# A change to a kernel

A Trainium2 kernel in Tile. Each change is traced through the code before it is run; then its result is given, and at the end why.

## The inputs

From the reference program:

~~~python
kernel_name = 'mk_adj_preln_d2_adj_512_3d8471'
def setup_inputs(seed: int = 0):
    np.random.seed(seed)
    _w = jnp.asarray
    def _rec_inputs():
        import jax
        import jax.numpy as jnp
        _gk = jax.random.key(seed)
        x = -0.0003929 + 0.9999 * jax.random.normal(jax.random.fold_in(_gk, 1), (64, 256, 512), jnp.float32)
        _a = jax.random.bernoulli(jax.random.fold_in(_gk, 2), 0.0625, (256, 256))
        _a = jnp.logical_or(_a, jnp.swapaxes(_a, -1, -2))
        _a = jnp.logical_or(_a, jnp.eye(256, dtype=bool))
        _af = _a.astype(jnp.float32)
        _af = _af * jax.random.uniform(jax.random.fold_in(_gk, 3), (256, 256), jnp.float32, 0.05, 1)
        adj = _af
        return x, adj
    x, adj = _rec_inputs()
    def _L0_gnn_setup():
        import jax, jax.numpy as jnp
        import numpy as np
        B, N, D, O = (8, 4096, 512, 512)
        key = jax.random.key(seed)
        k1, k2, k3, k4 = jax.random.split(key, 4)
        x = jax.random.normal(k1, (B, N, D), dtype=jnp.float32)
        adj = jax.random.uniform(k2, (N, N), dtype=jnp.float32)
        weight = jax.random.normal(k3, (D, O), dtype=jnp.float32) * 0.02
        bias = jax.random.normal(k4, (O,), dtype=jnp.float32) * 0.02
        return {'x': x, 'adj': adj, 'weight': weight, 'bias': bias}
    _L0_gnn_all = _L0_gnn_setup()
    _L0_gnn_in = {k: v for k, v in _L0_gnn_all.items() if k in ('weight', 'bias', )}
    del _L0_gnn_all
    def _L1_gnn_setup():
        import jax, jax.numpy as jnp
        import numpy as np
        B, N, D, H = (4, 2048, 512, 8)
        HD = D // H
        key = jax.random.key(seed)
        ks = jax.random.split(key, 10)
        x = jax.random.normal(ks[0], (B, N, D), dtype=jnp.float32)
        adj = (jax.random.uniform(ks[1], (N, N)) < 0.1).astype(jnp.float32)
        s = 1.0 / np.sqrt(D)
        Wq = jax.random.normal(ks[2], (D, D), dtype=jnp.float32) * s
        Wk = jax.random.normal(ks[3], (D, D), dtype=jnp.float32) * s
        Wv = jax.random.normal(ks[4], (D, D), dtype=jnp.float32) * s
        Wo = jax.random.normal(ks[5], (D, D), dtype=jnp.float32) * s
        bq = jnp.zeros((D,), jnp.float32)
        bk = jnp.zeros((D,), jnp.float32)
        bv = jnp.zeros((D,), jnp.float32)
        bo = jnp.zeros((D,), jnp.float32)
        return {'x': x, 'adj': adj, 'Wq': Wq, 'bq': bq, 'Wk': Wk, 'bk': bk, 'Wv': Wv, 'bv': bv, 'Wo': Wo, 'bo': bo}
    _L1_gnn_all = _L1_gnn_setup()
    _L1_gnn_in = {k: v for k, v in _L1_gnn_all.items() if k in ('Wq', 'bq', 'Wk', 'bk', 'Wv', 'bv', 'Wo', 'bo', )}
    del _L1_gnn_all
    return {
        "x": x,
        "adj": adj,
        "L0_gnn_weight": _L0_gnn_in["weight"],
        "L0_gnn_bias": _L0_gnn_in["bias"],
        "L1_gnn_Wq": _L1_gnn_in["Wq"],
        "L1_gnn_bq": _L1_gnn_in["bq"],
        "L1_gnn_Wk": _L1_gnn_in["Wk"],
        "L1_gnn_bk": _L1_gnn_in["bk"],
        "L1_gnn_Wv": _L1_gnn_in["Wv"],
        "L1_gnn_bv": _L1_gnn_in["bv"],
        "L1_gnn_Wo": _L1_gnn_in["Wo"],
        "L1_gnn_bo": _L1_gnn_in["bo"],
    }
~~~

## The kernel

This version passes the check below. Parts that the changes do not touch are left out, as marked.

~~~python
from contextlib import ExitStack
import concourse.bass as bass
import concourse.tile as tile
from concourse import mybir
from concourse.masks import make_identity
from concourse._compat import with_exitstack
F32 = mybir.dt.float32
I32 = mybir.dt.int32
AF = mybir.ActivationFunctionType
ALU = mybir.AluOpType
AX = mybir.AxisListType
P = 128
EPS = 1e-5
SCALE = 1.0 / 8.0
MASKED = -1000000000.0
BOUND = 1.0e22
def load_weight(nc, pool, w, name):
    t = pool.tile([P, w.shape[0] // P, w.shape[1]], F32, name=name)
    nc.sync.dma_start(t, w.rearrange("(c p) o -> p c o", p=P))
    return t
def load_row(queue, pool, b, name):
    t = pool.tile([P, b.shape[0]], F32, name=name)
    queue.dma_start(t, bass.AP(tensor=b.tensor, offset=b.offset, ap=[[0, P], [1, b.shape[0]]]))
    return t
def load_column(nc, pool, b, name):
    t = pool.tile([P, b.shape[0] // P], F32, name=name)
    nc.sync.dma_start(t, b.rearrange("(c p) -> p c", p=P))
    return t
def moments(nc, pool, mv, t, src, name):
    st = pool.tile([P, nc.vector.BN_STATS_DIM], F32, tag="st", name=f"st_{name}_{t}")
    nc.vector.bn_stats(st, src)
    nc.vector.bn_aggr(mv[:, t, :], st)
def norm_scales(nc, pool, mhalf, mv, name):
    n = mv.shape[1]
    rs = pool.tile([P, n], F32, tag="rs", name=f"rs_{name}")
    nb = pool.tile([P, n], F32, tag="nb", name=f"nb_{name}")
    nc.gpsimd.tensor_scalar(rs, mv[:, :, 1], EPS, None, op0=ALU.add)
    nc.gpsimd.tensor_tensor(rs, rs, mhalf[:, :n], op=ALU.pow)
    nc.gpsimd.tensor_scalar(nb, mv[:, :, 0], -1.0, None, op0=ALU.mult)
    nc.gpsimd.tensor_tensor(nb, nb, rs, op=ALU.mult)
    return rs, nb
def general_path(tc, x, adj, w0, b0, wq, bq, wk, bk, wv, bv, wo, bo, out):
    nc = tc.nc
    B, N, D = x.shape
    H, HD = 8, D // 8
    DC, NT, HP = D // P, N // P, H // 2
    with ExitStack() as ctx:
        const = ctx.enter_context(tc.tile_pool(name="g_const", bufs=1))
        act = ctx.enter_context(tc.tile_pool(name="g_act", bufs=1))
        att = ctx.enter_context(tc.tile_pool(name="g_att", bufs=2))
        small = ctx.enter_context(tc.tile_pool(name="g_small", bufs=2))
        psum = ctx.enter_context(tc.tile_pool(name="g_psum", bufs=1, space=bass.MemoryType.PSUM))
        adj_sb = const.tile([P, NT, N], F32, name="g_adj")
# ... lines 54 to 64 left out
        ident = const.tile([P, P], F32, name="g_ident")
        make_identity(nc, ident)
        mhalf = const.tile([P, NT], F32, name="g_mhalf")
        nc.vector.memset(mhalf, -0.5)
        adjT = const.tile([P, NT, N], F32, name="g_adjT")
        pa = psum.tile([P, NT, N], F32, tag="mm", name="g_pa", bufs=2)
# ... lines 71 to 74 left out
        mask = const.tile([P, NT, N], F32, name="g_mask")
# ... lines 76 to 78 left out
        def body(i):
            xt = act.tile([P, NT, D], F32, name="g_xt")
            nc.sync.dma_start(xt, x[bass.ds(i, 1)].rearrange("b (t p) d -> p (b t) d", p=P))
            mv = small.tile([P, NT, 2], F32, name="g_mv0")
# ... lines 83 to 85 left out
            h = act.tile([P, NT, D], F32, name="g_h")
            for t in range(NT):
                nc.scalar.activation(h[:, t, :], xt[:, t, :], AF.Relu, bias=nb[:, t:t + 1], scale=rs[:, t:t + 1])
            nc.gpsimd.tensor_tensor(xt, xt, b0_r[:, None, :].to_broadcast([P, NT, D]), op=ALU.add)
            yT = act.tile([P, DC, N], F32, name="g_yT")
            for d in range(DC):
                ps = psum.tile([P, N], F32, tag="mm", name=f"g_py{d}", bufs=2)
# ... lines 93 to 96 left out
            x1 = act.tile([P, NT, D], F32, name="g_x1")
            mv = small.tile([P, NT, 2], F32, name="g_mv1")
            for t in range(NT):
                ps = psum.tile([P, D], F32, tag="mm", name=f"g_pw{t}", bufs=2)
# ... lines 101 to 106 left out
            h1T = act.tile([P, DC, N], F32, name="g_h1T")
            for t in range(NT):
                h1 = act.tile([P, D], F32, name="g_h1")
                nc.scalar.activation(h1, x1[:, t, :], AF.Relu, bias=nb[:, t:t + 1], scale=rs[:, t:t + 1])
                ps = psum.tile([P, DC, P], F32, tag="mm", name=f"g_ph{t}", bufs=2)
                for d in range(DC):
                    nc.tensor.transpose(ps[:, d, :], h1[:, d * P:(d + 1) * P], ident)
                nc.vector.tensor_copy(h1T[:, :, t * P:(t + 1) * P], ps)
            nc.gpsimd.tensor_tensor(x1, x1, bo_r[:, None, :].to_broadcast([P, NT, D]), op=ALU.add)
            qk = []
            for w, bias, n in ((wq_sb, bq_c, "q"), (wk_sb, bk_c, "k")):
                o = act.tile([P, HP, N], F32, name=f"g_{n}T")
                for m in range(HP):
                    ps = psum.tile([P, N], F32, tag="mm", name=f"g_p{n}{m}", bufs=2)
# ... lines 121 to 125 left out
            v = act.tile([P, NT, D], F32, name="g_v")
            for t in range(NT):
                ps = psum.tile([P, D], F32, tag="mm", name=f"g_pv{t}", bufs=2)
# ... lines 129 to 132 left out
            oT = act.tile([P, HP, N], F32, name="g_oT")
            for hp in range(HP):
                ps = psum.tile([P, 2, NT * N], F32, tag="sc", name=f"g_sc{hp}")
# ... lines 136 to 140 left out
                a = att.tile([P, 2 * NT, N], F32, tag="a", name=f"g_a{hp}")
                nc.vector.scalar_tensor_tensor(a.rearrange("p (j t) m -> p j (t m)", j=2), ps, SCALE, mask_b,
                                               op0=ALU.mult, op1=ALU.add)
                nmax = small.tile([P, 2 * NT], F32, name="g_nmax")
                nc.vector.tensor_reduce(nmax, a, AX.X, ALU.max, negate=True)
                den = small.tile([P, 2 * NT], F32, name="g_den")
# ... lines 147 to 149 left out
                rden = small.tile([P, 2 * NT], F32, name="g_rden")
                nc.vector.reciprocal(rden, den)
                for i4 in range(2 * NT):
                    nc.gpsimd.tensor_scalar(a[:, i4, :], a[:, i4, :], rden[:, i4:i4 + 1], None, op0=ALU.mult)
                po = psum.tile([P, N], F32, tag="po", name=f"g_po{hp}")
                aT = att.tile([P, 2, NT, N], F32, tag="aT", name=f"g_aT{hp}")
                for j in range(2):
                    ps = psum.tile([P, NT, N], F32, tag="mm", name=f"g_tr{hp}{j}", bufs=2)
# ... lines 158 to 166 left out
            for t in range(NT):
                ps = psum.tile([P, D], F32, tag="mm", name=f"g_pp{t}", bufs=2)
# ... lines 169 to 192 left out
):
    nc = tc.nc
    B, N, D = x.shape
    H, HD = 8, D // 8
    DC = D // P
    NT = N // P
    GB = 2
    T = GB * NT
    GN = GB * N
    NG = B // GB
    HQ = 2
    HF = D // 2
    assert (N, D, HD, GN) == (256, 512, 64, 512)
    keep = ctx.enter_context(tc.tile_pool(name="keep", bufs=1))
    stats = keep.tile([P, 2, NG * HQ], F32, name="stats")
    flag = keep.tile([1, 1], I32, name="flag")
    main = ExitStack()
    const = main.enter_context(tc.tile_pool(name="const", bufs=1))
    dram = main.enter_context(tc.tile_pool(name="between", bufs=1, space=bass.MemoryType.DRAM))
    xpool = main.enter_context(tc.tile_pool(name="x", bufs=4))
    act = main.enter_context(tc.tile_pool(name="act", bufs=1))
    tmp = main.enter_context(tc.tile_pool(name="tmp", bufs=3))
    small = main.enter_context(tc.tile_pool(name="small", bufs=4))
    psum = main.enter_context(tc.tile_pool(name="psum", bufs=1, space=bass.MemoryType.PSUM))
    main.enter_context(tc.manual_schedule())
    free_banks, bank_of, whole = list(range(8)), {}, [False] * 8
    def bank(shape, name, seed=None):
        i = next(i for i in free_banks if seed is None or whole[i])
        free_banks.remove(i)
        t = psum.tile(shape, F32, tag=f"bank{i}", name=name)
        bank_of[id(t)] = (i, t)
        if seed is not None:
            nc.scalar.copy(t, seed[:, None, :].to_broadcast(shape))
        return t
    def give(t, all_written=True):
        i = bank_of.pop(id(t))[0]
        free_banks.append(i)
        whole[i] = all_written
    clock, later, entered = [0], [], [0]
    def after(delay, fn, *args):
        entered[0] += 1
        later.append((clock[0] + delay, entered[0], fn, args))
    def tick():
        clock[0] += 1
        due = sorted((e for e in later if e[0] <= clock[0]), key=lambda e: e[:2])
        later[:] = [e for e in later if e[0] > clock[0]]
        for _, _, fn, args in due:
            fn(*args)
    X, H0, Q, K, V, OT = {}, {}, {}, {}, {}, {}
    NI = P // 32
    def by_block(dram_k, i):
        return dram_k.rearrange("(i t b) d -> i b t d", i=NI, t=NT)[i]
    def blocks_of(xt, i, k):
        return xt[32 * i:32 * i + 32, k * NT:(k + 1) * NT, :]
    def load(g):
        X[g] = xpool.tile([P, T, D], F32, tag="x", name=f"x_{g}")
        for k in range(GB):
            for i in range(NI):
                nc.sync.dma_start(blocks_of(X[g], i, k), by_block(x[g * GB + k], i))
    def quarter(xt, i, k):
        return xt[:, k * NT:(k + 1) * NT, i * HF:(i + 1) * HF]
    X1 = [dram.tile([GB, N, D], F32, name=f"residual_{g}") for g in range(NG)]
    HT = [dram.tile([P, DC, NI, GB, N // NI], F32, name=f"hidden_{g}") for g in range(NG)]
    load(0)
    adj_r = tmp.tile([P, NT, N], F32, tag="u", name="adj_r")
# ... lines 258 to 261 left out
    ident = const.tile([P, P], F32, name="ident")
    make_identity(nc, ident)
    mhalf = const.tile([P, T], F32, name="mhalf")
    nc.vector.memset(mhalf, -0.5)
    ones = const.tile([P, HD], F32, name="ones")
    nc.vector.memset(ones, 1.0)
    adjT = const.tile([P, NT, N], F32, name="adjT")
    def turn_adjacency():
        adj_p = tmp.tile([P, NT, N], F32, tag="u", name="adj_p")
        for u in range(NT):
            nc.vector.tensor_copy(adj_p[:, u, :].rearrange("p (t i b) -> p i t b", i=NI, t=NT),
                                  adj_r[:, u, :].rearrange("p (i t b) -> p i t b", i=NI, t=NT))
        pa = bank([P, NT, N], "pa")
        for t in range(NT):
            for u in range(NT):
                nc.tensor.transpose(pa[:, t, u * P:(u + 1) * P],
                                    adj_p[:, u, t * P:(t + 1) * P], ident)
        nc.vector.tensor_copy(adjT, pa)
        give(pa, False)
    maskT = const.tile([P, NT, N], F32, name="maskT")
    maskT_f = maskT.rearrange("p k n -> p (k n)")
    top = const.tile([P, N], F32, name="top")
    top_b = top[:, None, :].to_broadcast([P, 2 * NT, N])
    def masks():
        adj_sb = tmp.tile([P, NT, N], F32, tag="u", name="adj_sb")
# ... lines 287 to 301 left out
        rowmax = small.tile([P, NT], F32, tag="rowmax", name="rowmax", bufs=1)
        nc.vector.tensor_reduce(rowmax, adj_sb, AX.X, ALU.max)
        spread = tmp.tile([P, NT, P], F32, tag="u", name="spread")
# ... lines 305 to 312 left out
    def load_layer1(n):
        w, bias = {"q": (wq, bq), "k": (wk, bk), "v": (wv, bv), "o": (wo, bo)}[n]
        if n in "qk":
            L1[n] = load_weight(nc, const, w, f"w{n}_sb"), load_column(nc, const, bias, f"b{n}_c")
        elif n == "v":
            L1[n] = load_weight(nc, const, w, "wv_sb"), None
        else:
            bv_c = const.tile([P, DC], F32, name="bv_c")
            wo_sb = const.tile([P, DC, D], F32, name="wo_sb")
# ... lines 322 to 328 left out
    def out_bias():
        wo_sb, bo_r, bv_c = L1["o"]
        bvb = tmp.tile([P, DC, P], F32, tag="u", name="bvb")
        nc.vector.tensor_copy(bvb, bv_c[:, :, None].to_broadcast([P, DC, P]))
        yield
        ps = bank([P, D], "pbo")
        for d in range(DC):
            nc.tensor.matmul(ps, bvb[:, d, :], wo_sb[:, d, :], start=(d == 0), stop=(d == DC - 1))
        nc.vector.tensor_tensor(bo_r, ps, bo_r, op=ALU.add)
        give(ps)
        split_bias(bo_r)
    W = {}
    def weight_sums(eng, w, n, spread=None):
        def part(i, j):
            return w[:, 2 * j:2 * j + 2, i * HF:(i + 1) * HF]
        s = {m: const.tile([P, 2, HF], F32, name=f"w{n}_{m}") for m in ("s1", "s2", "s4")}
        ops = ((s["s1"], part(1, 0), part(1, 1), ALU.add), (s["s2"], s["s1"], part(0, 0), ALU.subtract),
               (part(1, 0), part(0, 0), part(1, 0), ALU.subtract), (s["s4"], part(0, 1), s["s2"], ALU.subtract))
        for i, (o, p, q, op) in enumerate(ops):
            todo = lambda o=o, p=p, q=q, op=op: eng.tensor_tensor(o, p, q, op=op)
            if spread is None:
                todo()
            else:
                after(spread[i], todo)
        W[n] = dict(s, a11=part(0, 0), a12=part(0, 1), a22=part(1, 1), s3=part(1, 0))
    class Halves:
        def __init__(self, name, tokens, which):
            self.tokens = tokens
            self.t = {n: act.tile([P, 2, N], F32, tag=f"{n}{which}", name=f"{n}_{name}")
                      for n in ("t1", "t2", "t3", "t4")}
        def operand(self, n, c=slice(0, 2)):
            if n[0] == "t":
                return self.t[n][:, c, :]
            j, k = int(n[1]) - 1, int(n[2]) - 1
            return self.tokens[k][:, 2 * j:2 * j + 2, :][:, c, :]
        def sums(self, eng, which=("t1", "t2", "t3", "t4"), c=slice(0, 2)):
            args = {"t1": ("b12", "b11"), "t2": ("b22", "t1"), "t3": ("b22", "b12"), "t4": ("b21", "t2")}
            for n in which:
                p, q = args[n]
                eng.tensor_tensor(self.t[n][:, c, :], self.operand(p, c), self.operand(q, c), op=ALU.subtract)
    def product(ps, s, a, halves, b, by_token, start=True, stop=True):
        for m in range(2):
            for c in range(2):
                w, y = s[a][:, c, :], halves.operand(b, c)
                lhs, rhs = (y[:, m * P:(m + 1) * P], w) if by_token else (w[:, m * P:(m + 1) * P], y)
                nc.tensor.matmul(ps[:, m, :], lhs, rhs, start=(start and m + c == 0), stop=(c == 1),
                                 skip_group_check=True)
    def project(s, halves, by_token, name, place, first, done=None, seeds=()):
        def put(ps, i, k):
            first(place(i, k), ps, i)
        def more(ps, i, k):
            o = place(i, k)
            add(o, ps, o)
        def complete(i, k):
            if done:
                done(i, k)
        pa, pc = seeds or (bank([P, 2, N], f"{name}a"), None)
        product(pa, s, "a11", halves, "b11", by_token, start=not seeds, stop=False)
        put(pa, 0, 0)
# ... lines 388 to 393 left out
        yield
        product(pa, s, "s2", halves, "t2", by_token, start=False, stop=False)
        put(pa, 1, 0)
        yield
        pc = pc or bank([P, 2, N], f"{name}c")
        product(pc, s, "s3", halves, "t3", by_token, start=not seeds, stop=False)
        put(pc, 1, 1)
        yield
        product(pa, s, "s1", halves, "t1", by_token, start=False, stop=False)
        more(pa, 1, 1)
        complete(1, 1)
        yield
        product(pc, s, "a22", halves, "t4", by_token, start=False)
        more(pc, 1, 0)
        give(pc)
# ... lines 409 to 415 left out
    ONCE = {"a12": "b21", "a22": "t4", "s4": "b22"}
    FIRST2 = 2
    W2, spare = {}, []
    def block_sums(n):
        todo = []
        for a in ONCE:
            w = W[n][a]
            def part(i, j):
                return w[:, j, i * P:(i + 1) * P]
            s1, s2, s4 = (spare.pop(0) for _ in range(3))
            W2[n, a] = dict(a11=part(0, 0), a12=part(0, 1), a22=part(1, 1), s1=s1, s2=s2, s3=part(1, 0), s4=s4)
            for o, p, q, op in ((s1, part(1, 0), part(1, 1), ALU.add), (s2, s1, part(0, 0), ALU.subtract),
                                (part(1, 0), part(0, 0), part(1, 0), ALU.subtract), (s4, part(0, 1), s2, ALU.subtract)):
                todo.append((nc.gpsimd.tensor_tensor, o, p, q, op))
        return todo
    class Blocks:
        def __init__(self, x, t):
            self.x, self.t = x, t
        def operand(self, n):
            if n[0] == "t":
                return self.t[..., {"t1": 0, "t3": 1, "t2": 2, "t4": 3}[n], :]
            return self.x[..., int(n[1]) - 1, int(n[2]) - 1, :]
        def sums(self, eng):
            t, op = self.t, ALU.subtract
            eng.tensor_tensor(t[..., 0:2, :], self.x[..., :, 1, :], self.x[..., 0, :, :], op=op)
            eng.tensor_tensor(t[..., 2, :], self.operand("b22"), t[..., 0, :], op=op)
            eng.tensor_tensor(t[..., 3, :], self.operand("b21"), t[..., 2, :], op=op)
    def project2(n, halves, blocks, by_token, name, place, first, done=None, seeds=(), add_up=False):
        s = W[n]
        def part(t, i, k):
            m, h = (k, i) if by_token else (i, k)
            t = t if m is None else t[:, m:m + 1, :]
            return t.rearrange("p m (h j) -> p (m h) j", j=P) if h is None else t[:, :, h * P:(h + 1) * P]
        class Inner:
            def __init__(self, a, i, k, own, shared):
                self.w, self.x, self.own, self.shared = W2[n, a], blocks[ONCE[a]], own, shared
                self.sum, self.r = shared[:, 0:1, :], shared[:, 1:2, :]
                self.o = place(i, k)
            def mm(self, o, a, b, start=False):
                lhs, rhs = self.w[a], self.x.operand(b)
                if by_token:
                    lhs, rhs = rhs, lhs
                nc.tensor.matmul(o[:, 0, :], lhs, rhs, start=start, stop=True, skip_group_check=True)
            def begin(self, src, i, k):
                first(part(self.o, i, k), src, 0, None if by_token else i)
            def add(self, src, i, k):
                o = part(self.o, i, k)
                add(o, src if src.shape[1] == o.shape[1] else src.to_broadcast([P, o.shape[1], P]), o)
            def u1(self):
                self.mm(self.sum, "a11", "b11", True)
            def only(self, *quarters, fresh=False):
                for q in quarters:
                    a, b = {(0, 0): ("a12", "b21"), (0, 1): ("s4", "b22"), (1, 0): ("a22", "t4")}[q]
                    self.mm(part(self.own, *q), a, b, fresh)
                    fresh = False
            def u2(self):
                self.mm(self.sum, "s2", "t2")
            def s3t3(self):
                self.mm(self.r, "s3", "t3")
            def u3(self):
                self.mm(self.sum, "s1", "t1")
        def put(ps, i, k):
            first(place(i, k), ps, i)
        def more(ps, i, k):
            o = place(i, k)
            add(o, ps, o)
        def complete(i, k):
            if done:
                done(i, k)
        pa, pc = seeds or (bank([P, 2, N], f"{name}a"), None)
        product(pa, s, "a11", halves, "b11", by_token, start=not seeds, stop=False)
        put(pa, 0, 0)
        yield
        pc = pc or bank([P, 2, N], f"{name}c")
        product(pc, s, "s3", halves, "t3", by_token, start=not seeds, stop=False)
        put(pc, 1, 1)
        yield
        product(pa, s, "s2", halves, "t2", by_token, start=False, stop=False)
        put(pa, 1, 0)
        yield
# ... lines 496 to 500 left out
        for p in inner:
            if p is not p3 or add_up:
                p.add(p.sum, 0, 0)
            else:
# ... lines 505 to 511 left out
        yield
        product(pa, s, "s1", halves, "t1", by_token, start=False, stop=False)
        more(pa, 1, 1)
        complete(1, 1)
        yield
        for p in inner:
            p.u2()
            p.s3t3()
            if p is not p3 or add_up:
                p.add(p.sum, 1, 0)
                p.add(p.r, 1, None)
# ... lines 523 to 544 left out
    def add(o, ps, u):
        nc.vector.tensor_tensor(o, ps, u, op=ALU.add)
    def add_to(o, ps, i):
        add(o, ps, o)
    def split_bias(row):
        nc.vector.tensor_tensor(row[:, HF:], row[:, HF:], row[:, :HF], op=ALU.subtract)
    def seeded(row, name):
        return tuple(bank([P, 2, N], f"{name}{b}", seed=row[:, h * HF:(h + 1) * HF]) for h, b in enumerate("ac"))
    def ready(g, moments_at, scales_at, relus_at, batches=1):
        xt = X[g]
        mv = small.tile([P, T, 2], F32, tag="mv", name=f"mv0_{g}")
        n = T // batches
        h = []
        def scales(i):
            h.append(norm_scales(nc, small, mhalf, mv[:, i * n:(i + 1) * n, :], f"0_{g}_{i}"))
            if i == 0:
                H0[g] = act.tile([P, T, D], F32, tag="h", name=f"h_{g}", bufs=2)
        def relu(t):
            rs, nb = h[t // n]
            nc.scalar.activation(H0[g][:, t, :], xt[:, t, :], AF.Relu,
                                 bias=nb[:, t % n:t % n + 1], scale=rs[:, t % n:t % n + 1])
        for t in range(T):
            after(moments_at[t], moments, nc, small, mv, t, xt[:, t, :], f"0_{g}")
            if (t + 1) % n == 0:
                after(scales_at[t // n], scales, t // n)
            after(relus_at[t], relu, t)
    Y, YH, HS, AT = {}, {}, {}, {}
    def begin_y(g):
        yT = Y[g] = act.tile([P, DC, GN], F32, tag=f"yT{g % 2}", name=f"yT_{g}")
        YH[g] = Halves(f"y_{g}", [yT[:, :, k * N:(k + 1) * N] for k in range(GB)], (g + 1) % 2)
        return yT
    def first_adjacency():
        yT, h = begin_y(0), H0.pop(0)
        pss = {}
        def part(d, b):
            if d not in pss:
                pss[d] = bank([P, GN], f"py_{d}")
            for k in range(NT):
                nc.tensor.matmul(pss[d][:, b * N:(b + 1) * N], h[:, b * NT + k, d * P:(d + 1) * P],
                                 adjT[:, k, :], start=(b + k == 0), stop=(k == NT - 1), skip_group_check=True)
        for d in range(DC):
            part(d, 0)
        for d in range(DC):
# ... lines 588 to 590 left out
            give(ps)
            YH[0].sums(nc.gpsimd, ("t1",) if d < 2 else ("t2",), d % 2)
            if d == 3:
                YH[0].sums(nc.gpsimd, ("t3", "t4"))
            yield
    def adjacency_sums():
        def block(j, k):
            return adjT[:, j - 1, (k - 1) * P:k * P]
        t = act.tile([P, 4, P], F32, tag="t24o", name="adjT_t")
        AT.update(b11=block(1, 1), b21=block(2, 1), b22=block(2, 2), t1=t[:, 0, :], t2=t[:, 1, :], t3=t[:, 2, :],
                  t4=t[:, 3, :])
        for o, p, q in (("t1", block(1, 2), block(1, 1)), ("t2", block(2, 2), AT["t1"]),
                        ("t3", block(2, 2), block(1, 2)), ("t4", block(2, 1), AT["t2"])):
            nc.gpsimd.tensor_tensor(AT[o], p, q, op=ALU.subtract)
    def feature_sums(g):
        def block(i, j):
            return H0[g].rearrange("p (b j) d -> p b j d", b=GB)[:, :, j - 1, (i - 1) * HF:i * HF]
        s12 = act.tile([P, 2, GB, HF], F32, tag="t2", name=f"hs12_{g}")
        s4 = act.tile([P, GB, HF], F32, tag="t24", name=f"hs4_{g}")
        HS[g] = dict(a11=block(1, 1), a12=block(1, 2), a22=block(2, 2), s1=s12[:, 0], s2=s12[:, 1], s3=block(2, 1), s4=s4)
        for o, p, q, op in ((s12[:, 0], block(2, 1), block(2, 2), ALU.add), (s12[:, 1], s12[:, 0], block(1, 1), ALU.subtract),
                            (block(2, 1), block(1, 1), block(2, 1), ALU.subtract)):
            nc.gpsimd.tensor_tensor(o, p, q, op=op)
    def last_feature_sum(g):
        nc.gpsimd.tensor_tensor(HS[g]["s4"], HS[g]["a12"], HS[g]["s2"], op=ALU.subtract)
    def adjacency(g):
        yT = begin_y(g)
        H0.pop(g)
        def place(i, k):
            return yT[:, 2 * i:2 * i + 2, :].rearrange("p c (b k n) -> p c b k n", b=GB, k=NT)[:, :, :, k, :]
        def product(ps, a, b, start=True):
            for c in range(2):
                for m in range(GB):
                    nc.tensor.matmul(ps[:, c, m, :], HS[g][a][:, m, c * P:(c + 1) * P], AT[b],
                                     start=(start and c + m == 0), stop=True, skip_group_check=True)
        def new(n):
            return bank([P, 2, GB, P], f"py_{g}{n}")
        def more(ps, i, k):
            o = place(i, k)
            add(o, ps, o)
        pa = new("a")
        product(pa, "a11", "b11")
        nc.scalar.copy(place(0, 0), pa)
        yield
        pc = new("c")
        product(pc, "s3", "t3")
        nc.scalar.copy(place(1, 1), pc)
        yield
        product(pa, "s2", "t2", False)
        nc.scalar.copy(place(1, 0), pa)
        yield
        pb = new("b")
        product(pb, "a12", "b21")
        more(pb, 0, 0)
        give(pb)
        yield
        product(pa, "s1", "t1", False)
        more(pa, 1, 1)
        yield
        product(pc, "a22", "t4", False)
        more(pc, 1, 0)
        give(pc)
        yield
        product(pa, "s4", "b22", False)
        nc.scalar.copy(place(0, 1), pa)
        give(pa)
        after(1, YH[g].sums, nc.gpsimd, ("t1", "t2"))
        after(3, YH[g].sums, nc.gpsimd, ("t3", "t4"))
        yield
    def layer0(g, seeds):
        xt, halves = X.pop(g), YH.pop(g)
        mv = small.tile([P, T, 2], F32, tag="mv", name=f"mv1_{g}")
        h1 = act.tile([P, T, D], F32, tag="h1", name=f"h1_{g}")
        r = act.tile([P, DC * NI, GB, NT, 32], F32, tag="r", name=f"r_{g}")
        done = []
        def relu(k, rs, nb):
            for t in range(NT):
                nc.scalar.activation(h1[:, k * NT + t, :], xt[:, k * NT + t, :], AF.Relu,
                                     bias=nb[:, t:t + 1], scale=rs[:, t:t + 1])
        def turn(k):
            for t in range(NT):
                nc.vector.transpose(r[:, :, k, t, :], h1[:, k * NT + t, :].rearrange("p (j b) -> p j b", b=32))
        def leave_residual(k):
            for i in range(NI):
                nc.sync.dma_start(by_block(X1[g][k], i), blocks_of(xt, i, k))
        def leave_hidden():
            dst = HT[g].rearrange("(j f) d i k n -> i f d j (k n)", f=32)
            for i in range(NI):
                nc.sync.dma_start(dst[i], r[32 * i:32 * i + 32].rearrange("p (d j) k t b -> p d j (k t b)", j=NI))
        def finished(i, k):
            done.append(k)
            if done.count(k) == 2:
                s = slice(k * NT, (k + 1) * NT)
                for t in range(k * NT, (k + 1) * NT):
                    moments(nc, small, mv, t, xt[:, t, :], f"1_{g}")
                rs, nb = norm_scales(nc, small, mhalf, mv[:, s, :], f"1_{g}_{k}")
                wait = 3
                after(wait, relu, k, rs, nb)
                after(1 if len(done) < 4 else 2, leave_residual, k)
                after(wait + 1, turn, k)
                if len(done) == 4:
                    after(wait + 2, leave_hidden)
        yield from project(W["0"], halves, True, f"w_{g}", lambda i, k: quarter(xt, i, k), add_to, finished, seeds)
    H1T, HH, HO = {}, {}, {}
    def load_hidden(g):
        H1T[g] = xpool.tile([P, GB, DC, N], F32, tag="x", name=f"h1T_{g}")
        for k in range(GB):
            nc.sync.dma_start(H1T[g][:, k].rearrange("p d n -> p (d n)").rearrange("p (i n) -> p i n", n=N // NI),
                              HT[g][:, :, :, k, :].rearrange("p d i n -> p (d i) n"))
    def load_residual(g):
        X[g] = xpool.tile([P, T, D], F32, tag="x", name=f"x1_{g}")
        nc.sync.dma_start(X[g], X1[g].rearrange("k (t p) d -> p (k t) d", p=P))
    def hidden_sums(g, *steps):
        HH[g] = Halves(f"h_{g}", [H1T[g][:, k] for k in range(GB)], 0 if g else 1)
        for step, n in zip(steps, ("t3", "t1", "t2", "t4")):
            after(step, HH[g].sums, nc.gpsimd, (n,))
    H2, O2 = {}, {}
    def block_hidden(g, step):
        t = act.tile([P, GB, 4, P], F32, tag="t2", name=f"t2_{g}")
        t4 = act.tile([P, 4, P], F32, tag="t24", name=f"t24_{g}")
        x = H1T[g][:, :, 2:4, :].rearrange("p k c (n j) -> p k c n j", j=P)
        H2[g] = block_sums_of(x, t, HH[g], t4, nc.gpsimd, step)
    def block_outputs(g, eng, step):
        x = OT[g][:, 2:4, :].rearrange("p c (k n j) -> p k c n j", k=GB, j=P)
        if g < NG - 1:
            t4 = act.tile([P, 4, P], F32, tag="t24o", name=f"t24o_{g}")
            t = AS["rest"][:, 2:4, :].rearrange("p k (q j) -> p k q j", j=P)
        else:
            t4 = act.tile([P, 4, P], F32, tag="t24", name=f"t24o_{g}")
            t = act.tile([P, GB, 4, P], F32, tag="t2", name=f"t2o_{g}")
        O2[g] = block_sums_of(x, t, HO[g], t4, eng, step)
    def block_sums_of(x, t, halves, t4, eng, step):
        both = Blocks(x, t)
        last = Blocks(halves.t["t4"].rearrange("p c (n j) -> p c n j", j=P), t4)
        after(step, both.sums, eng)
        after(step + 1, last.sums, eng)
        return {"b21": Blocks(x[:, 0], t[:, 0]), "b22": Blocks(x[:, 1], t[:, 1]), "t4": last}
    def queries_keys(g):
        for n, store in (("q", Q), ("k", K)):
            store[g] = {}
            bias = L1[n][1]
            def first(o, ps, i, m=None):
                for c in range(2) if m is None else (m,):
                    to, src = (o[:, c, :], ps[:, c, :]) if m is None else (o, ps)
                    nc.scalar.activation(to, src, AF.Identity, bias=bias[:, 2 * i + c:2 * i + c + 1])
            def place(i, k):
                if (i, k) not in store[g]:
                    store[g][i, k] = act.tile([P, 2, N], F32, tag=f"{n}{i}{k}", name=f"{n}_{g}_{i}{k}")
                return store[g][i, k]
            if g < FIRST2:
                yield from project(W[n], HH[g], False, f"{n}_{g}", place, first)
            else:
                yield from project2(n, HH[g], H2[g], False, f"{n}_{g}", place, first)
    def values(g):
        v = act.tile([P, HQ, GB, NT, HF], F32, tag="yT0", name=f"v_{g}")
        V[g] = {(i, k): v[:, i, k] for i in range(HQ) for k in range(GB)}
        def first(o, ps, i, m=None):
            nc.scalar.copy(o, ps)
        def place(i, k):
            return V[g][i, k]
        if g < FIRST2:
            yield from project(W["v"], HH.pop(g), True, f"v_{g}", place, first)
        else:
            yield from project2("v", HH.pop(g), H2.pop(g), True, f"v_{g}", place, first)
    def quarter_of(batch, i):
        return batch.rearrange("(t p) d -> p t d", p=P)[:, :, i * HF:(i + 1) * HF]
    def seed_outputs(g):
        return seeded(L1["o"][1], f"o_{g}")
    def post(g, seeds):
        xt = X.pop(g)
        halves = HO.pop(g)
        def place(i, k):
            return quarter(xt, i, k)
        complete = []
        def done(i, k):
            complete.append(k)
            if g == NG - 1:
                nc.sync.dma_start(quarter_of(out[g * GB + k], i), quarter(xt, i, k))
            elif complete.count(k) == 2:
                nc.sync.dma_start(out[g * GB + k].rearrange("(t p) d -> p t d", p=P), xt[:, k * NT:(k + 1) * NT, :])
        if g < FIRST2:
            yield from project(W["o"], halves, True, f"o_{g}", place, add_to, done, seeds)
        else:
            yield from project2("o", halves, O2.pop(g), True, f"o_{g}", place, add_to, done, seeds, add_up=True)
    A, AS = {}, {}
    def score(g, qd, sum_delay):
        pair = [act.tile([P, GB, 2 * NT, N], F32, tag="h", name=f"a_{g}_{qd}_{c}", bufs=2) for c in range(2)]
        for c in range(2):
            for b in range(GB):
                ps = [bank([P, NT * N], f"sc_{g}_{qd}_{c}{b}_{j}") for j in range(2)]
                q, k = Q[g][qd, b], K[g][qd, b]
                for kt in range(NT):
                    for j in range(2):
                        nc.tensor.matmul(ps[j][:, kt * N:(kt + 1) * N],
                                         k[j * HD:(j + 1) * HD, c, kt * P:(kt + 1) * P],
                                         q[j * HD:(j + 1) * HD, c, :], start=(kt == 0), stop=True,
                                         skip_group_check=True)
                a = A[c, b] = pair[c][:, b]
                for j in range(2):
                    nc.vector.scalar_tensor_tensor(a[:, j * NT:(j + 1) * NT, :].rearrange("p k n -> p (k n)"),
                                                   ps[j], SCALE, maskT_f, op0=ALU.mult, op1=ALU.add)
                    give(ps[j])
                if g == NG - 1 and c + b == 2:
                    after(2, lambda a: nc.vector.tensor_tensor(a, a, top_b, op=ALU.subtract), a)
                else:
                    nc.gpsimd.tensor_tensor(a, a, top_b, op=ALU.subtract)
                after((3, 4, 5, 8 if sum_delay > 3 else 6)[2 * c + b], exponent, a)
                after(sum_delay + 2 * c + b, key_sum, g, qd, c, b)
    def exponent(a):
        nc.scalar.activation(a, a, AF.Exp)
    def key_sum(g, qd, c, b):
        if c + b == 0:
            AS["all"] = act.tile([P, 2, GB, 2, N], F32, tag="h1", name=f"as_{g}_{qd}")
        AS[c, b] = AS["all"][:, c, b]
        a4 = A[c, b].rearrange("p (j k) n -> p j k n", j=2)
        nc.gpsimd.tensor_tensor(AS[c, b], a4[:, :, 0, :], a4[:, :, 1, :], op=ALU.add)
    def attend(g, qd):
        pd = bank([P, GN], f"pden_{g}_{qd}")
        po = [bank([P, GN], f"pav_{g}_{qd}_{f}") for f in range(2)]
        for b in range(GB):
            for h in range(4):
                nc.tensor.matmul(pd[h * 32:(h + 1) * 32, b * N:(b + 1) * N], ones[:, 0:32], AS[h // 2, b][:, h % 2, :],
                                 start=(b == 0), stop=True, tile_position=(0, h * 32), skip_group_check=True)
        for b in range(GB):
            v = V[g][qd, b]
            for k in range(NT):
                for f in range(2):
                    for h in range(4):
                        nc.tensor.matmul(po[f][h * 32:(h + 1) * 32, b * N:(b + 1) * N],
                                         v[:, k, h * HD + f * 32:h * HD + f * 32 + 32],
                                         A[h // 2, b][:, (h % 2) * NT + k, :],
                                         start=(b + k == 0), stop=(k == NT - 1), tile_position=(0, h * 32),
                                         skip_group_check=True)
        i = g * HQ + qd
        if i == 0:
            AS["rest"] = act.tile([P, 4, GN], F32, tag="yT1", name="rest")
        den, rden = AS["rest"][:, 0, :], AS["rest"][:, 1, :]
        nc.scalar.activation(den, pd, AF.Identity, accum_out=stats[:, 0, i:i + 1])
        give(pd)
        def invert(c):
            nc.vector.reciprocal(rden[:, c * P:(c + 1) * P], den[:, c * P:(c + 1) * P])
        early = 2 if g >= FIRST2 and (g, qd) != (NG - 1, 1) else 4
        for c in range(early):
            invert(c)
        if qd == 0:
            last = g == NG - 1
            OT[g] = (xpool if last else act).tile([P, DC, GN], F32, tag="x" if last else "r", name=f"oT_{g}")
            HO[g] = Halves(f"o_{g}", [OT[g][:, :, k * N:(k + 1) * N] for k in range(GB)], 0 if last else 1)
        def note():
            nc.scalar.activation(den, rden, AF.Identity, accum_out=stats[:, 1, i:i + 1])
        def divide():
            for c in range(early, 4):
                invert(c)
            for f in range(2):
                nc.vector.tensor_tensor(OT[g][:, 2 * qd + f, :], po[f], rden, op=ALU.mult)
                give(po[f])
            after(2 if (g, qd) == (NG - 1, 1) else 3, note)
            wait = 7 if (g, qd) == (NG - 2, 1) else 0
            sums = lambda: HO[g].sums(nc.gpsimd, ("t3", "t2", "t4") if qd else ("t1",))
            if wait:
                after(wait, sums)
            else:
                sums()
            if qd and g >= FIRST2:
                block_outputs(g, nc.gpsimd, wait + 1 if g >= NG - 2 else 2)
        after(1, divide)
    def run(gen, steps=99):
        for _ in zip(range(steps), gen):
            tick()
    side = [[] for _ in range(NG)]
    mask_steps, bias_steps = masks(), out_bias()
    STEPS = 7
    for i, n in enumerate("qkvo"):
        side[2 + 2 * i].append((load_layer1, n))
        side[4 + 4 * i].append((lambda n: weight_sums(nc.gpsimd, L1[n][0], n, [2 + STEPS * j for j in range(4)]), n))
    for i in range(2):
        side[13 + i].append((lambda: next(bias_steps, None),))
    for i in range(7):
        side[20 + i].append((lambda: next(mask_steps, None),))
    ready(0, (0, 0, 2, 2), (0, 2), (1, 1, 3, 3), batches=2)
    load(1)
    ready(1, (4, 4, 4, 4), (4,), (5, 5, 6, 6))
    after(6, feature_sums, 1)
    after(7, last_feature_sum, 1)
    tick()
    turn_adjacency()
    adjacency_sums()
    split_bias(b0_r)
    tick()
    weight_sums(nc.vector, w0_sb, "0", (0, 0, 6, 7))
    load(2)
    tick()
    tick()
    steps = first_adjacency()
    run(steps, 3)
    seeds = seeded(b0_r, "w_0")
    run(steps)
    for g in range(NG - 1):
        for fn, *args in side[g]:
            fn(*args)
        if g + 2 < NG:
            ready(g + 2, (1, 1, 1, 1), (1,), (3, 3, 3, 3))
            after(4, feature_sums, g + 2)
            after(5, last_feature_sum, g + 2)
        weighted, turned = layer0(g, seeds), adjacency(g + 1)
        for i, n in enumerate((0, 0, 0, 1, 1, 2, 3) if g == 0 else (1, 1, 2, 2, 1, 0, 0)):
            next(weighted)
            for _ in range(n):
                next(turned)
            if i == 5:
                seeds = seeded(b0_r, f"w_{g + 1}")
            tick()
            if i == 2 and g + 3 < NG:
                load(g + 3)
        for rest in (weighted, turned):
            for _ in rest:
                pass
        if g == NG - 3:
            load_hidden(0)
    load_hidden(1)
    hidden_sums(0, 1, 1, 2, 2)
    steps = layer0(NG - 1, seeds)
    run(steps, 4)
    run(queries_keys(0))
    score(0, 0, 6)
    tick()
    run(steps)
    hidden_sums(1, 1, 2, 6, 7)
    run(values(0))
    for g in range(NG):
        attend(g, 0)
        load_residual(g)
        if g + 2 < NG:
            load_hidden(g + 2)
        score(g, 1, 5 if g < NG - 1 else 3)
        tick()
        if g == 0:
            for n, tag in ((4 * DC, "w0_sb"), (4, "w0_s1"), (4, "w0_s2"), (4, "w0_s4"), (4, "adjT"), (4, "b0_r")):
                t = const.tile([P, n, P], F32, tag=tag, name=f"spare_{tag}")
                spare.extend(t[:, i, :] for i in range(n))
        for n, at in (("q", 7),) if g == 0 else (("k", 1), ("v", 5)) if g == 1 else (("o", 2),) if g == 2 else ():
            for i, work in enumerate(block_sums(n)):
                after(at + i // 3, *work)
        if g + 1 < NG:
            run(queries_keys(g + 1))
        else:
            last = post(g - 1, seed_outputs(g - 1))
            run(last, 6)
        attend(g, 1)
        if g + 1 < NG:
            score(g + 1, 0, 5)
            tick()
            steps = values(g + 1)
            run(steps, 5)
            seeds = seed_outputs(g) if g + 2 < NG else None
            run(steps)
            if g + 2 < NG:
                hidden_sums(g + 2, 2, 3, 4, 5)
                if g + 2 >= FIRST2:
                    block_hidden(g + 2, 6)
                run(post(g, seeds))
    run(last)
    last = post(NG - 1, seed_outputs(NG - 1))
    run(last, 2)
    bad = tmp.tile([P, 2 * NG * HQ], F32, tag="u", name="bad")
    worst = small.tile([P, 1], F32, tag="worst", name="worst", bufs=1)
    nc.vector.tensor_scalar(bad, stats.rearrange("p s i -> p (s i)"), BOUND, None, op0=ALU.is_gt)
    nc.vector.tensor_reduce(worst, bad, AX.X, ALU.max)
    pf = bank([1, 1], "pf")
    nc.tensor.matmul(pf, worst, ones[:, 0:1], start=True, stop=True)
    nc.vector.tensor_copy(flag, pf)
    give(pf, False)
    run(last)
    main.close()
    again = nc.values_load(flag[0:1, 0:1], min_val=0, max_val=P)
    with tc.If(again > 0):
        general_path(tc, x, adj, w0, b0, wq, bq, wk, bk, wv, bv, wo, bo, out)
_INS = ['x', 'adj', 'L0_gnn_weight', 'L0_gnn_bias', 'L1_gnn_Wq', 'L1_gnn_bq', 'L1_gnn_Wk', 'L1_gnn_bk',
        'L1_gnn_Wv', 'L1_gnn_bv', 'L1_gnn_Wo', 'L1_gnn_bo']
_OUTS = [((64, 256, 512), 'float32')]
def kernel(**inputs):
    import numpy as _np
    import concourse.bacc as _bacc
    import concourse.tile as _tile
    from concourse import mybir as _mybir
    from concourse.bass_utils import run_bass_kernel_spmd as _run
    nc = _bacc.Bacc("TRN2", target_bir_lowering=False, num_devices=1)
    arrays, args = {}, []
    for name in _INS:
        a = _np.ascontiguousarray(inputs[name])
        arrays[f"in_{name}_dram"] = a
        args.append(nc.dram_tensor(f"in_{name}_dram", a.shape, _mybir.dt.from_np(a.dtype), kind="ExternalInput").ap())
    for i, (shape, dtype) in enumerate(_OUTS):
        dt = _mybir.dt.from_np(_np.dtype(dtype))
        args.append(nc.dram_tensor(f"out_{i}_dram", shape, dt, kind="ExternalOutput").ap())
    with _tile.TileContext(nc) as tc:
        kernel_body(tc, *args)
    r = _run(nc, [arrays], core_ids=[0])
    got = tuple(r.results[0][f"out_{i}_dram"] for i in range(len(_OUTS)))
    return got[0]
~~~

## The check

Each version is built for the chip and then run in the instruction-level simulator with its race detector on. The run must end, and the outputs must be finite and agree with the reference within bounds. A version can fail by a data race, a semaphore race, a deadlock, NaN or inf, wrong values, a read of memory that it has not written, or a refusal by the build. The simulator fills memory that was never written with NaN and refuses most reads of bytes that still belong to an earlier tile. Tile gives a tile its slot at its first write; tiles of one tag take their slots in the order in which the code first writes them, while other ready work may be reordered; a deadlock over slots is found when the kernel is built.

## Change 1, to the kernel above

~~~diff
--- before.py
+++ after.py
@@ -684,7 +684,7 @@
                 for t in range(k * NT, (k + 1) * NT):
                     moments(nc, small, mv, t, xt[:, t, :], f"1_{g}")
                 rs, nb = norm_scales(nc, small, mhalf, mv[:, s, :], f"1_{g}_{k}")
-                wait = 3
+                wait = 3 if g < NG - 1 else 6
                 after(wait, relu, k, rs, nb)
                 after(1 if len(done) < 4 else 2, leave_residual, k)
                 after(wait + 1, turn, k)
@@ -773,7 +773,7 @@
         else:
             yield from project2("o", halves, O2.pop(g), True, f"o_{g}", place, add_to, done, seeds, add_up=True)
     A, AS = {}, {}
-    def score(g, qd, sum_delay):
+    def score(g, qd, sum_delay, exps=(3, 4, 5, 8)):
         pair = [act.tile([P, GB, 2 * NT, N], F32, tag="h", name=f"a_{g}_{qd}_{c}", bufs=2) for c in range(2)]
         for c in range(2):
             for b in range(GB):
@@ -794,7 +794,7 @@
                     after(2, lambda a: nc.vector.tensor_tensor(a, a, top_b, op=ALU.subtract), a)
                 else:
                     nc.gpsimd.tensor_tensor(a, a, top_b, op=ALU.subtract)
-                after((3, 4, 5, 8 if sum_delay > 3 else 6)[2 * c + b], exponent, a)
+                after(exps[2 * c + b], exponent, a)
                 after(sum_delay + 2 * c + b, key_sum, g, qd, c, b)
     def exponent(a):
         nc.scalar.activation(a, a, AF.Exp)
@@ -845,12 +845,19 @@
                 nc.vector.tensor_tensor(OT[g][:, 2 * qd + f, :], po[f], rden, op=ALU.mult)
                 give(po[f])
             after(2 if (g, qd) == (NG - 1, 1) else 3, note)
-            wait = 7 if (g, qd) == (NG - 2, 1) else 0
-            sums = lambda: HO[g].sums(nc.gpsimd, ("t3", "t2", "t4") if qd else ("t1",))
-            if wait:
-                after(wait, sums)
+            wait = 0
+            if qd == 0:
+                HO[g].sums(nc.gpsimd, ("t1",))
+            elif g < NG - 2:
+                HO[g].sums(nc.gpsimd, ("t3", "t2", "t4"))
+            elif g == NG - 2:
+                wait = 8
+                after(7, HO[g].sums, nc.gpsimd, ("t3",))
+                after(8, HO[g].sums, nc.vector, ("t2",))
+                after(8, HO[g].sums, nc.gpsimd, ("t4",))
             else:
-                sums()
+                HO[g].sums(nc.vector, ("t3", "t2"))
+                HO[g].sums(nc.gpsimd, ("t4",))
             if qd and g >= FIRST2:
                 block_outputs(g, nc.gpsimd, wait + 1 if g >= NG - 2 else 2)
         after(1, divide)
@@ -869,12 +876,12 @@
         side[20 + i].append((lambda: next(mask_steps, None),))
     ready(0, (0, 0, 2, 2), (0, 2), (1, 1, 3, 3), batches=2)
     load(1)
-    ready(1, (4, 4, 4, 4), (4,), (5, 5, 6, 6))
-    after(6, feature_sums, 1)
-    after(7, last_feature_sum, 1)
+    ready(1, (4, 4, 4, 4), (4,), (8, 8, 8, 8))
+    after(4, adjacency_sums)
+    after(8, feature_sums, 1)
+    after(8, last_feature_sum, 1)
     tick()
     turn_adjacency()
-    adjacency_sums()
     split_bias(b0_r)
     tick()
     weight_sums(nc.vector, w0_sb, "0", (0, 0, 6, 7))
@@ -890,10 +897,10 @@
             fn(*args)
         if g + 2 < NG:
             ready(g + 2, (1, 1, 1, 1), (1,), (3, 3, 3, 3))
-            after(4, feature_sums, g + 2)
-            after(5, last_feature_sum, g + 2)
+            after(4 if g else 5, feature_sums, g + 2)
+            after(5 if g else 6, last_feature_sum, g + 2)
         weighted, turned = layer0(g, seeds), adjacency(g + 1)
-        for i, n in enumerate((0, 0, 0, 1, 1, 2, 3) if g == 0 else (1, 1, 2, 2, 1, 0, 0)):
+        for i, n in enumerate((0, 0, 1, 2, 2, 2, 0) if g == 0 else (1, 1, 2, 2, 1, 0, 0)):
             next(weighted)
             for _ in range(n):
                 next(turned)
@@ -912,7 +919,7 @@
     steps = layer0(NG - 1, seeds)
     run(steps, 4)
     run(queries_keys(0))
-    score(0, 0, 6)
+    score(0, 0, 7, (4, 5, 7, 9))
     tick()
     run(steps)
     hidden_sums(1, 1, 2, 6, 7)
@@ -922,7 +929,7 @@
         load_residual(g)
         if g + 2 < NG:
             load_hidden(g + 2)
-        score(g, 1, 5 if g < NG - 1 else 3)
+        score(g, 1, *((5,) if g < NG - 1 else (3, (3, 4, 5, 6))))
         tick()
         if g == 0:
             for n, tag in ((4 * DC, "w0_sb"), (4, "w0_s1"), (4, "w0_s2"), (4, "w0_s4"), (4, "adjT"), (4, "b0_r")):
@@ -956,6 +963,7 @@
     worst = small.tile([P, 1], F32, tag="worst", name="worst", bufs=1)
     nc.vector.tensor_scalar(bad, stats.rearrange("p s i -> p (s i)"), BOUND, None, op0=ALU.is_gt)
     nc.vector.tensor_reduce(worst, bad, AX.X, ALU.max)
+    run(last, 3)
     pf = bank([1, 1], "pf")
     nc.tensor.matmul(pf, worst, ones[:, 0:1], start=True, stop=True)
     nc.vector.tensor_copy(flag, pf)
~~~

### Trace

1. The diff, in order.
 - `layer0`: `wait` becomes 6 for g = 31 (NG = 64 // 2 = 32). It shifts `relu`, `turn` and `leave_hidden`, and so tags "h1" and "r".
 - `score`: exponent delays become the parameter `exps`, default (3, 4, 5, 8).
 - `divide`: the HO sums are split between GpSimd and VectorE for g ≥ 30; `wait` is 8 at (30, 1).
 - Start: `adjacency_sums` moves to clock 4; group 1's relus and feature sums move to clock 8.
 - Main loop, g = 0: feature sums at +5 and +6; the adjacency steps become (0, 0, 1, 2, 2, 2, 0). Tags "t2", "t24"; PSUM banks.
 - `score(0, 0, 7, (4, 5, 7, 9))`: tag "h1" through `key_sum`.
 - `score(31, 1, ...)` passes (3, 4, 5, 6), the value the old expression gave.
 - `run(last, 3)` before `pf`: PSUM banks.

2. Start. Four ticks precede `run(steps, 3)`. `adjacency_sums` runs in the tick to clock 4, after `turn_adjacency` (called at clock 1) wrote `adjT`. `AT` is first read in `adjacency(1)`, inside the main loop. Are group 1's feature sums ahead of their relus? `first_adjacency` (partly left out) shows one `yield` per d, so the ticks reach 5, 6, 7 and then 8. At clock 8 the sort key is (time, entered); `ready(1, ...)` entered the relus before `after(8, feature_sums, 1)`, and that before `last_feature_sum`. H0[1] is written before it is summed.

3. Main loop, g = 0, clock 8 on entry. `adjacency(1)` has 7 yields and 1+2+2+2 = 7. At i = 4 its step 5 issues the last reads of `s12_1`; the tick to 13 then runs `feature_sums(2)`, whose `s12_2` reuses tag "t2". At i = 5 step 7 reads `s4_1`; the tick to 14 writes `s4_2`. Both rewrites follow the old tile's last reader in code order. The relus of group 2 are at 11, before 13.

4. Banks there. After `turn_adjacency` bank 0 is free but not whole; `py_0..3` take 1 to 4; the seeds take 1 and 2. `py_1a` and `py_1c` take two more and `py_1b` one briefly. With at most one temporary bank in `project`, eight suffice. At i = 5 `seeded` needs two whole banks: 3 and 4 were fully written by `py_2` and `py_3` and given back. No exhaustion appears.

5. YH[1]. Its last step is now at clock 13, so t1 and t2 come at 14 and t3 and t4 at 16, each one tick earlier than before. `layer0(1)` starts at clock 15 with `b11`. The earlier writes only help.

6. `layer0(31)` against `score(0, 0)`. Both use tag "h1", bufs = 1: `h1_31`, first written by `relu`, and `AS["all"]`, first written by `key_sum` with c + b = 0. Which is first written first? Let S be the clock when `score(0, 0, 7, (4, 5, 7, 9))` is called. `key_sum` entries are at S+7, S+8, S+9, S+10; exponents at S+4, S+5, S+7, S+9.
 `tick()` gives S+1. `run(steps)` resumes after four yields. `project` is partly left out, but `finished` needs two completions of one k. Completion (1, 1) is at the "s1" step, and (1, 0) cannot precede the printed `more(pc, 1, 0)` of the "a22" step. The main loop's seven bare `next(weighted)` imply seven yields, so "s1" runs at S+1 and "a22" at S+2. Token 0 finishes at S+2 and its relu is at S+8; token 1's follows at S+9.

7. Before the change the relu was at S+2+3 = S+5 and the first key sum at S+6, so `h1_31` came first. Now the key sum at S+7 comes before the relu at S+8. Could the unseen lines reverse this? If the left-out part held one yield fewer, "a22" would run at S+1 and the relu at S+7; `score` entered its `key_sum` earlier, so the tie still puts `AS["all"]` first. The slot goes to `as_0_0`, and `h1_31` gets it only after every reader of `as_0_0`.

8. Who reads `as_0_0`? `attend(0, 0)`: `ones[:, 0:32], AS[h // 2, b][:, h % 2, :]` for all four (c, b). Those matmuls need `key_sum` of (1, 1) at S+10, which needs `exponent(a)` of (1, 1) at S+9. That exponent is a ScalarE instruction behind the token-0 relu of S+8. The Trainium skill's PSUM page states that the ScalarE queue is strict FIFO.
 The chain: relu(h1_31) waits for the slot → release of `as_0_0` → `attend(0, 0)` matmuls → `key_sum` (1, 1) → exponent (1, 1) → behind relu(h1_31) on ScalarE. It closes.

9. Could reordering open the ring? The kernel enters `tc.manual_schedule()`, which by its name keeps each engine's code order. Only a scheduler that moved the ready exponent ahead of the blocked relu would escape; the data dependences alone hold no cycle. A second ring exists: `turn` on VectorE waits for the relus, while the later `more` adds of `values(0)`, which `attend(0, 0)` needs through V, queue behind it. The cycle involves slots, so the build would find it.

10. `divide`. At g = 31, VectorE runs t3 = b22 − b12 and t2 = b22 − t1, with t1 written at qd = 0; GpSimd's t4 reads t2, a tracked dependence. All operands are in SBUF and start at partition 0. At (30, 1), t3 is entered at 7, t2 then t4 at 8, and `block_outputs` at 9 and 10, so writers precede readers among themselves. The exact consumer step in `post(30)` depends on `project2`'s left-out yields.

11. `run(last, 3)` moves `pf` to a later point of `project2`, where inner banks may be held. The bank count depends on left-out lines 496 to 544, so this stays unsettled. `bad` and `worst` are already written, and `pf` still reads `worst` afterwards.

12. Weighing. The start and the main loop's order close on printed lines; the consumer step in `post(30)` and step 11 stay lesser unknowns. The swapped first writes of tag "h1" are met on every in-order schedule and make a slot cycle through ScalarE. The forecast is a deadlock, most likely reported at build time.

Verdict before the run: it deadlocks (chance of passing: 10 in 100).

### Result

The version deadlocked.

~~~text
DeadlockException: Deadlock detected!
Tile h1_31_5711 (needed by I-5967, InstActivation from kernel.py::668) is waiting for a slot of tag 'h1' of pool 'act' (bufs=1); all of that tag's slots are held by as_0_0_5957.
If the tiles on a line above must be live at the same time, raise bufs= for their tag or give some of them another tag.
  line 994, in kernel: with _tile.TileContext(nc) as tc:
~~~

## Trying a fix

Steps 6 to 8 found this fault: `h1_31`, needed by the Relu, waits for the one "h1" slot that `as_0_0` holds. The changed `wait` must put the first relu before S+7. Delaying the key sums past S+8 instead would crowd `attend(0, 0)`.

~~~diff
--- before.py
+++ after.py
@@ -685,5 +685,5 @@
                     moments(nc, small, mv, t, xt[:, t, :], f"1_{g}")
                 rs, nb = norm_scales(nc, small, mhalf, mv[:, s, :], f"1_{g}_{k}")
-                wait = 3 if g < NG - 1 else 6
+                wait = 3 if g < NG - 1 else 4
                 after(wait, relu, k, rs, nb)
                 after(1 if len(done) < 4 else 2, leave_residual, k)
~~~

With a delay of 4 the token-0 relu comes at S+6, before the first key sum at S+7, so `h1_31` takes the slot first. The turns likely follow at S+7 and S+8; no Vector or Scalar work up to there needs a key sum. This is the old order moved by one tick. Tracing reached line 994, so `run(last, 3)` did not exhaust the banks. A second slot cycle, or a late `block_outputs` behind left-out yields, remains the risk. Chance of passing: 87 in 100.

The patched version passed the check.

The run confirms that `h1_31` now gets the slot first; the version was not run on a chip. It cures the fault and keeps one of the three ticks that the change added to `wait`. "This is the old order moved by one tick" is false in detail: the exponent delays went from (3, 4, 5, 8) to (4, 5, 7, 9), the third by two. No run tried a larger `sum_delay` in `score(0, 0, ...)`. If `project` has exactly seven yields, `attend(0, 0)` is called at S+11, and a `sum_delay` of 9 would enter the last `key_sum` only at S+12, after `attend` looks up `AS[1, 1]`; that count rests on left-out lines.

## Why change 1 failed

The deciding rule, that tiles of one tag take their slots in the order of their first writes, is in the stated check. At a tie the earlier entry in `later` runs first, so the relu needs a smaller clock than the first `key_sum`.

On a chip. The build stops while the instructions are being ordered, so no program exists and nothing reaches a chip.

The trace in hindsight. Steps 6 to 8 decided it.

Step 7's fallback holds as counted. Four yields are printed before "a22" and `run(steps, 4)` consumes four, so "a22" cannot run before S+1 nor the relu before S+7, and the tie still puts `key_sum` first. The seven bare `next(weighted)` calls require at least seven yields but do not say where they stand, so the swapped order does not depend on the left-out lines.

Step 6's place of "s1" and "a22" rests on left-out lines, and so does the S+6 of the try. Step 9's reading of `manual_schedule` "by its name" was a guess; the result fits it. Its second ring is not borne out: by the same count the first `turn` is at S+9, and the only printed `more` add of `values(0)` behind it writes V[0][1, 0], while `attend(0, 0)` reads V[0][0, b]. Step 11's bank doubt is answered by the patched version, which keeps `run(last, 3)` and passes.

To carry over. When a change moves the first write of a tile, recount the order of all first writes to its tag, and check whether freeing the slot that a tile then waits for needs work queued behind the waiting write.
